# Shorter tail for the attention phase: the last head group's value product, and the order of the final projections and stores

A Trainium2 kernel in raw Bass, reviewed for correctness before it was run.

## The reference

~~~python
import numpy as np
import jax
import jax.numpy as jnp
def _softmax(x, axis=-1):
    return jax.nn.softmax(x, axis=axis)
def _gelu(x):
    return jax.nn.gelu(x, approximate=True)
def _silu(x):
    return jax.nn.silu(x)
def _sigmoid(x):
    return jax.nn.sigmoid(x)
def _layernorm(x, axis=-1, eps=1e-05):
    m = jnp.mean(x, axis=axis, keepdims=True)
    v = jnp.var(x, axis=axis, keepdims=True)
    return (x - m) / jnp.sqrt(v + eps)
def _scatter_add(tgt, idx, src, axis=0):
    return tgt.at[idx].add(src)
def _segment_sum(src, seg, n):
    return jax.ops.segment_sum(src, seg, n)
kernel_name = 'mk_xattn_seq_d1_seqx_r2_14dead'
def setup_inputs(seed: int=0):
    np.random.seed(seed)
    _w = jnp.asarray
    def _rec_inputs():
        import jax
        import jax.numpy as jnp
        _rk = jax.random.key(seed)
        x = -0.0001233 + 1 * jax.random.normal(jax.random.fold_in(_rk, 1), (32, 512, 640), jnp.float32)
        _lenS = 512 - jax.random.randint(jax.random.fold_in(_rk, 7), (32,), 0, max(1, 512 // 4) + 1, jnp.int32)
        _lenS2 = 77 - jax.random.randint(jax.random.fold_in(_rk, 8), (32,), 0, max(1, 77 // 4) + 1, jnp.int32)
        _ctx_2048P = jax.random.normal(jax.random.fold_in(_rk, 11), (32, 16, 1024), jnp.float32)
        _ctx_2048c = jax.random.dirichlet(jax.random.fold_in(_rk, 511), 0.3 * jnp.ones((16,), jnp.float32), (32, 77))
        _ctx_2048t = jnp.einsum('bsk,bkd->bsd', _ctx_2048c, _ctx_2048P)
        _ctx_2048t = _ctx_2048t * jax.lax.rsqrt(jnp.mean(jnp.square(_ctx_2048t)) + 1e-12) * 0.953939
        ctx_2048 = 0.00266749 + 0.998873 * (_ctx_2048t + 0.3 * jax.random.normal(jax.random.fold_in(_rk, 611), (32, 77, 1024), jnp.float32))
        return (x, ctx_2048)
    x, ctx_2048 = _rec_inputs()
    def _L0_xattn_setup():
        import jax, jax.numpy as jnp
        import numpy as np
        B, S, C = (2, 2048, 640)
        CA = 1024
        HEADS = 20
        HD = C // HEADS
        N_TXT, N_OBJ, N_OTH, N_IP = (77, 4, 4, 16)
        SCALE_OBJ = SCALE_OTH = SCALE_IP = 1.0
        RESCALE = 1.0
        def _heads(x):
            b, l, _ = x.shape
            return x.reshape(b, l, HEADS, HD).transpose(0, 2, 1, 3)
        def _merge(x):
            b, h, l, d = x.shape
            return x.transpose(0, 2, 1, 3).reshape(b, l, h * d)
        def _sdpa(q, k, v):
            scale = 1.0 / np.sqrt(HD).astype(np.float32)
            s = jnp.einsum('bhqd,bhkd->bhqk', q, k) * scale
            p = jax.nn.softmax(s, axis=-1)
            return jnp.einsum('bhqk,bhkd->bhqd', p, v)
        key = jax.random.key(seed)
        ks = jax.random.split(key, 16)
        g = lambda k, shp, fan: jax.random.normal(k, shp, jnp.float32) / np.sqrt(fan).astype(np.float32)
        return {'hidden_states': jax.random.normal(ks[0], (B, S, C), jnp.float32), 'encoder_hidden_states': jax.random.normal(ks[1], (B, N_TXT + N_OBJ + N_OTH + N_IP, CA), jnp.float32), 'to_q_w': g(ks[2], (C, C), C), 'to_k_w': g(ks[3], (CA, C), CA), 'to_v_w': g(ks[4], (CA, C), CA), 'to_k_object_w': g(ks[5], (CA, C), CA), 'to_v_object_w': g(ks[6], (CA, C), CA), 'to_k_others_w': g(ks[7], (CA, C), CA), 'to_v_others_w': g(ks[8], (CA, C), CA), 'to_k_ip_w': g(ks[9], (CA, C), CA), 'to_v_ip_w': g(ks[10], (CA, C), CA), 'to_out_w': g(ks[11], (C, C), C), 'to_out_b': jnp.zeros((C,), jnp.float32)}
    _L0_xattn_all = _L0_xattn_setup()
    _L0_xattn_in = {k: v for k, v in _L0_xattn_all.items() if k in ('to_q_w', 'to_k_w', 'to_v_w', 'to_k_object_w', 'to_v_object_w', 'to_k_others_w', 'to_v_others_w', 'to_k_ip_w', 'to_v_ip_w', 'to_out_w', 'to_out_b')}
    del _L0_xattn_all
    return {'x': x, 'ctx_2048': ctx_2048, 'L0_xattn_to_q_w': _L0_xattn_in['to_q_w'], 'L0_xattn_to_k_w': _L0_xattn_in['to_k_w'], 'L0_xattn_to_v_w': _L0_xattn_in['to_v_w'], 'L0_xattn_to_k_object_w': _L0_xattn_in['to_k_object_w'], 'L0_xattn_to_v_object_w': _L0_xattn_in['to_v_object_w'], 'L0_xattn_to_k_others_w': _L0_xattn_in['to_k_others_w'], 'L0_xattn_to_v_others_w': _L0_xattn_in['to_v_others_w'], 'L0_xattn_to_k_ip_w': _L0_xattn_in['to_k_ip_w'], 'L0_xattn_to_v_ip_w': _L0_xattn_in['to_v_ip_w'], 'L0_xattn_to_out_w': _L0_xattn_in['to_out_w'], 'L0_xattn_to_out_b': _L0_xattn_in['to_out_b']}
def reference(x, ctx_2048, L0_xattn_to_q_w, L0_xattn_to_k_w, L0_xattn_to_v_w, L0_xattn_to_k_object_w, L0_xattn_to_v_object_w, L0_xattn_to_k_others_w, L0_xattn_to_v_others_w, L0_xattn_to_k_ip_w, L0_xattn_to_v_ip_w, L0_xattn_to_out_w, L0_xattn_to_out_b):
    import jax
    import jax.numpy as jnp
    def _L0_xattn_ref(hidden_states, encoder_hidden_states, to_q_w, to_k_w, to_v_w, to_k_object_w, to_v_object_w, to_k_others_w, to_v_others_w, to_k_ip_w, to_v_ip_w, to_out_w, to_out_b):
        import jax, jax.numpy as jnp
        import numpy as np
        B, S, C = (2, 2048, 640)
        CA = 1024
        HEADS = 20
        HD = C // HEADS
        N_TXT, N_OBJ, N_OTH, N_IP = (77, 4, 4, 16)
        SCALE_OBJ = SCALE_OTH = SCALE_IP = 1.0
        RESCALE = 1.0
        def _heads(x):
            b, l, _ = x.shape
            return x.reshape(b, l, HEADS, HD).transpose(0, 2, 1, 3)
        def _merge(x):
            b, h, l, d = x.shape
            return x.transpose(0, 2, 1, 3).reshape(b, l, h * d)
        def _sdpa(q, k, v):
            scale = 1.0 / np.sqrt(HD).astype(np.float32)
            s = jnp.einsum('bhqd,bhkd->bhqk', q, k) * scale
            p = jax.nn.softmax(s, axis=-1)
            return jnp.einsum('bhqk,bhkd->bhqd', p, v)
        residual = hidden_states
        end = N_TXT
        ehs_txt = encoder_hidden_states[:, :end]
        ehs_obj = encoder_hidden_states[:, end:end + N_OBJ]
        ehs_oth = encoder_hidden_states[:, end + N_OBJ:end + N_OBJ + N_OTH]
        ehs_ip = encoder_hidden_states[:, end + N_OBJ + N_OTH:]
        q = _heads(hidden_states @ to_q_w)
        h_txt = _sdpa(q, _heads(ehs_txt @ to_k_w), _heads(ehs_txt @ to_v_w))
        h_obj = _sdpa(q, _heads(ehs_obj @ to_k_object_w), _heads(ehs_obj @ to_v_object_w))
        h_oth = _sdpa(q, _heads(ehs_oth @ to_k_others_w), _heads(ehs_oth @ to_v_others_w))
        h_ip = _sdpa(q, _heads(ehs_ip @ to_k_ip_w), _heads(ehs_ip @ to_v_ip_w))
        out = _merge(h_txt) + SCALE_OBJ * _merge(h_obj) + SCALE_OTH * _merge(h_oth) + SCALE_IP * _merge(h_ip)
        out = out @ to_out_w + to_out_b
        out = (out + residual) / RESCALE
        return out
    x = _L0_xattn_ref(x, ctx_2048, L0_xattn_to_q_w, L0_xattn_to_k_w, L0_xattn_to_v_w, L0_xattn_to_k_object_w, L0_xattn_to_v_object_w, L0_xattn_to_k_others_w, L0_xattn_to_v_others_w, L0_xattn_to_k_ip_w, L0_xattn_to_v_ip_w, L0_xattn_to_out_w, L0_xattn_to_out_b)
    return x
_drawn_inputs = setup_inputs
def setup_inputs(seed=0):
    import zlib
    import numpy as np
    out = dict(_drawn_inputs(seed))
    spreads = {'L0_xattn_to_out_b': (0.0, 0.1)}
    factors = {}
    for name, (base, spread) in spreads.items():
        noise = np.random.default_rng([zlib.crc32(name.encode()), seed]).standard_normal(out[name].shape)
        drawn = base * np.exp(spread * noise) if base else spread * noise
        out[name] = jnp.asarray(drawn.astype(out[name].dtype))
    for name, factor in factors.items():
        out[name] = (out[name] * factor).astype(out[name].dtype)
    return out
~~~

## The kernel before

This version passed the check below.

~~~python
import concourse.bass as bass
from concourse import mybir
from contextlib import ExitStack
F32, F32R = mybir.dt.float32, mybir.dt.float32r
ALU = mybir.AluOpType
ACT = mybir.ActivationFunctionType
AX = mybir.AxisListType
B, S, C = 32, 512, 640
N_TXT, CA = 77, 1024
HD = 32
P = 128
CC = C // P
KC = CA // P
QT = S // P
HG = P // HD
GK = HG * N_TXT
SQ = 32
KB = -(-N_TXT // SQ)
ROW = (HG - 1) * N_TXT + KB * SQ + 1
CQ = C // (P // SQ)
CK = CA // (P // SQ)
SCALE = HD ** -0.5
TOK = B * N_TXT
HALF = C // 2
DMA = 16
TB = 256
BLOCKS = -(-TOK // TB)
LAST = TOK - (BLOCKS - 1) * TB
WSLOTS = 8
BANKS = 8
OUTS = 4
CTILES = TB // P
def orders(*steps):
    return [[(word[0], int(word[1:] or 0)) for word in step.split()] for step in steps]
TENSOR = orders("S Q0 Q1 Q2 Q3 Q4 P3 V",
                "S Q0 Q1 Q2 Q3 Q4 P4 V",
                "S Q0 Q1 Q2 Q3 Q4 O0 V",
                "S Q0 Q1 Q2 Q3 Q4 O1 V",
                "S O2 Q0 Q1 Q2 Q3 Q4 V")
SCALAR = orders("S0 S1 S2 S3 D3 V",
                "S0 S1 S2 S3 V",
                "S0 S1 S2 S3 V",
                "S0 S1 S2 S3 E0 X0 X1 X2 X3 X4 V",
                "S0 S1 S2 S3 E1 E2 V")
VECTOR = orders("M W Z0 R0 Q R1 T0 Z1 R2 T1 R3 T2 Z2 T3 P3",
                "M W Z3 R0 Q R1 T0 Y0 R2 T1 R3 T2 Y1 T3 P4",
                "M W Z4 R0 Q R1 T0 Y2 R2 T1 R3 T2 Y3 T3 O0",
                "M W Y4 R0 Q R1 T0 R2 T1 R3 T2 T3 X0 X1 O1",
                "M X2 X3 X4 W R0 R1 T0 O2 R2 T1 Q R3 T2 T3")
POOL = orders(*["N0 N1 N2 N3"] * CC)
XT = 3
def tokens_of(j):
    return LAST if j == BLOCKS - 1 else TB
def cross_attention(nc, x, ctx, wq, wk, wv, wo, bias, out):
    k_scratch = nc.dram_tensor("k_scratch", (C, TOK), F32, kind="Internal").ap()
    v_scratch = nc.dram_tensor("v_scratch", (TOK, C), F32, kind="Internal").ap()
    p_scratch = nc.dram_tensor("p_scratch", (2, KB, P, HG * P), F32, kind="Internal").ap()
    with ExitStack() as stack:
        def sbuf(name, shape, dtype=F32):
            return stack.enter_context(nc.sbuf_tensor(name, shape, dtype))
        kept = {
            "x_raw": sbuf("x_raw", [P, 2, S // SQ, CQ]),
            "wq": sbuf("wq_split", [P, 2, CC, C], F32R),
            "wo": sbuf("wo_split", [P, 2, CC, C], F32R),
        }
        x_loaded = stack.enter_context(nc.semaphore("x_loaded"))
        x_v = x.rearrange("b (n q) (i c) -> b i q n c", q=SQ, i=P // SQ)
        out_v = out.rearrange("b (n q) (i c) -> b i q n c", q=SQ, i=P // SQ)
        project_context(nc, ctx, wq, wk, wv, wo, kept, k_scratch, v_scratch, x_v, x_loaded)
        attend(nc, x_v, bias, out_v, kept, k_scratch, v_scratch, p_scratch, x_loaded)
def project_context(nc, ctx, wq, wk, wv, wo, kept, k_scratch, v_scratch, x_v, x_loaded):
    with ExitStack() as stack:
        def sbuf(name, shape, dtype=F32):
            return stack.enter_context(nc.sbuf_tensor(name, shape, dtype))
        def sem(name):
            return stack.enter_context(nc.semaphore(name))
        I = P // SQ
        wq_s, wo_s = kept["wq"], kept["wo"]
        stage = kept["x_raw"][:, :, :, :].rearrange("p a n c -> p (a n c)").rearrange("p (w c) -> p w c", c=C)
        wk_s = sbuf("wk_split", [P, 2, KC, C], F32R)
        wv_s = sbuf("wv_split", [P, 2, KC, C], F32R)
        ctx_raw = sbuf("ctx_raw", [P, 2, TB // SQ, CK])
        ctx_turned = sbuf("ctx_turned", [P, 2, 2, TB])
        ctx_t = [sbuf(f"ctx_t{i}", [P, 2, KC, TB], F32R) for i in range(2)]
        kv_out = sbuf("kv_out", [P, OUTS, HALF])
        bank = [stack.enter_context(nc.psum_tensor(f"p1_bank{i}", [P, 512], F32)) for i in range(BANKS)]
        LOADS = ([(wk, k, 2) for k in range(0, KC, 2)] + [(wv, k, 2) for k in range(0, KC, 2)]
                 + [(wq, 0, 2), (wq, 2, 2), (wq, 4, 1)] + [(wo, 0, 2), (wo, 2, 2), (wo, 4, 1)])
        CHUNKS = [(load, dram, k0 + k) for load, (dram, k0, count) in enumerate(LOADS) for k in range(count)]
        WK, WV, WQ, WO = (range(a, b) for a, b in
                          ((0, KC), (KC, 2 * KC), (2 * KC, 2 * KC + CC), (2 * KC + CC, 2 * KC + 2 * CC)))
        SPLIT_INTO = [wk_s] * KC + [wv_s] * KC + [wq_s] * CC + [wo_s] * CC
        def staged(n):
            chunk = stage[:, n % WSLOTS, :]
            return chunk.rearrange("p (i k s) -> p k i s", i=I, s=SQ) if n in WO else chunk
        def split_part(n, part):
            chunk = SPLIT_INTO[n][:, part, CHUNKS[n][2], :]
            return chunk.rearrange("p (k i s) -> p k i s", i=I, s=SQ) if n in WO else chunk
        w_loaded = [sem(f"w_loaded{i}") for i in range(len(LOADS))]
        w_high, w_split = sem("w_high"), sem("w_split")
        first_loaded = [sem(f"first_loaded{i}") for i in range(2)]
        c_loaded = [sem(f"c_loaded{i}") for i in range(2)]
        t_turned, t_high, t_split = sem("t_turned"), sem("t_high"), sem("t_split")
        unit_done, unit_copied = sem("unit_done"), sem("unit_copied")
        unit_stored = [sem(f"unit_stored{i}") for i in range(OUTS)]
        ctx_v = ctx.rearrange("(n q) (i c) -> i q n c", q=SQ, i=I)
        TU = KC // 2
        VU = CTILES * 2
        def v_units(j):
            return [(t0, min(P, tokens_of(j) - t0), hf) for t0 in range(0, tokens_of(j), P) for hf in range(2)]
        def first_unit(kind, j):
            if j < 2:
                return CC * j if kind == "K" else 2 * CC + VU * j
            return (CC + VU) * j + (CC if kind == "V" else 0)
        block = stack.enter_context(nc.Block())
        @block.sync
        def _(sp):
            def load_block(j):
                if j >= 2:
                    sp.wait_ge(t_turned, TU * (j - 1))
                n0, n1 = j * TB // SQ, (j * TB + tokens_of(j)) // SQ
                for i in range(I):
                    sp.dma_start(ctx_raw[i * SQ:(i + 1) * SQ, j % 2, 0:n1 - n0, :], ctx_v[i][:, n0:n1, :])\
                      .then_inc(c_loaded[j % 2], DMA)
            def load_weights(which):
                for load in which:
                    dram, k0, count = LOADS[load]
                    n = CHUNKS.index((load, dram, k0))
                    if n + count > WSLOTS:
                        sp.wait_ge(w_split, n + count - WSLOTS)
                    w0 = n % WSLOTS
                    if dram is wo:
                        for w in range(count):
                            sp.dma_start(stage[:, (n + w) % WSLOTS, :], wo[(k0 + w) * P:(k0 + w + 1) * P, :])\
                              .then_inc(w_loaded[load], DMA)
                    else:
                        rows = dram.rearrange("(i k s) c -> i s k c", i=I, s=SQ)
                        for i in range(I):
                            sp.dma_start(stage[i * SQ:(i + 1) * SQ, w0:w0 + count, :], rows[i][:, k0:k0 + count, :])\
                              .then_inc(w_loaded[load], DMA)
            def load_first_half(half):
                c0 = half * CK // 2
                for i in range(I):
                    sp.dma_start(ctx_raw[i * SQ:(i + 1) * SQ, 0, :, c0:c0 + CK // 2],
                                 ctx_v[i][:, 0:TB // SQ, c0:c0 + CK // 2]).then_inc(first_loaded[half], DMA)
            load_first_half(0)
            load_weights(range(0, 2))
            load_first_half(1)
            load_weights(range(2, 4))
            load_block(1)
            load_weights(range(4, 8))
            load_block(2)
            load_weights(range(8, 11))
            load_block(3)
            load_weights(range(11, 14))
            load_block(4)
            sp.wait_ge(w_split, len(CHUNKS))
            for i in range(I):
                sp.dma_start(kept["x_raw"][i * SQ:(i + 1) * SQ, 0, :, :], x_v[0][i]).then_inc(x_loaded, DMA)
            for j in range(5, BLOCKS):
                load_block(j)
        @block.gpsimd
        def _(pool):
            def store_keys(j):
                tokens = tokens_of(j)
                for m in range(CC):
                    n = first_unit("K", j) + m
                    pool.wait_ge(unit_copied, n + 1)
                    pool.dma_start(k_scratch[m * P:(m + 1) * P, bass.ds(j * TB, tokens)],
                                   kv_out[:, n % OUTS, 0:tokens]).then_inc(unit_stored[n % OUTS], DMA)
            def store_values(j):
                for u, (t0, rows, hf) in enumerate(v_units(j)):
                    n = first_unit("V", j) + u
                    pool.wait_ge(unit_copied, n + 1)
                    pool.dma_start(v_scratch[bass.ds(j * TB + t0, rows), hf * HALF:(hf + 1) * HALF],
                                   kv_out[0:rows, n % OUTS, :]).then_inc(unit_stored[n % OUTS], DMA)
            store_keys(0)
            store_keys(1)
            store_values(0)
            store_values(1)
            for j in range(2, BLOCKS):
                store_keys(j)
                store_values(j)
            for i in range(OUTS):
                pool.wait_ge(unit_stored[i], DMA * len(range(i, (CC + VU) * BLOCKS, OUTS)))
        @block.scalar
        def _(act):
            def split_weights(which):
                for n in which:
                    load, dram, _ = CHUNKS[n]
                    act.wait_ge(w_loaded[load], DMA * (LOADS[load][2] if dram is wo else I))
                    nc.scalar.activation(split_part(n, 0), staged(n),
                                         ACT.Copy).then_inc(w_high, 1)
            def context_high(j, u):
                tokens = tokens_of(j)
                if j >= 2:
                    act.wait_ge(unit_done, first_unit("V", j - 2) + VU)
                act.wait_ge(t_turned, TU * j + u + 1)
                nc.scalar.activation(ctx_t[j % 2][:, 0, 2 * u:2 * u + 2, 0:tokens],
                                     ctx_turned[:, u % 2, :, 0:tokens], ACT.Copy).then_inc(t_high, 1)
            def keys_out(j, m):
                n, tokens = first_unit("K", j) + m, tokens_of(j)
                act.wait_ge(unit_done, n + 1)
                if n >= OUTS:
                    act.wait_ge(unit_stored[n % OUTS], DMA * (n // OUTS))
                nc.scalar.activation(kv_out[:, n % OUTS, 0:tokens], bank[n % BANKS][:, 0:tokens],
                                     ACT.Copy, scale=SCALE).then_inc(unit_copied, 1)
            def values_out(j):
                for u, (_, rows, _) in enumerate(v_units(j)):
                    n = first_unit("V", j) + u
                    act.wait_ge(unit_done, n + 1)
                    act.wait_ge(unit_stored[n % OUTS], DMA * (n // OUTS))
                    nc.scalar.activation(kv_out[0:rows, n % OUTS, :], bank[n % BANKS][0:rows, 0:HALF],
                                         ACT.Copy).then_inc(unit_copied, 1)
            for u in range(TU):
                context_high(0, u)
                split_weights(WK[2 * u:2 * u + 2])
            for u in range(TU):
                context_high(1, u)
            for m in range(CC - 1):
                keys_out(0, m)
            split_weights(WV[0:4])
            keys_out(0, CC - 1)
            split_weights(WV[4:8])
            for m in range(CC):
                keys_out(1, m)
            values_out(0)
            for u in range(TU):
                context_high(2, u)
            values_out(1)
            for j in range(2, BLOCKS):
                for m in range(CC):
                    keys_out(j, m)
                    if m < TU and j < BLOCKS - 1:
                        context_high(j + 1, m)
                    if j == 2:
                        split_weights(WQ[m:m + 1])
                    if j == 3:
                        split_weights(WO[m:m + 1])
                values_out(j)
        @block.vector
        def _(dve):
            def split_weights(which):
                for n in which:
                    dve.wait_ge(w_high, n + 1)
                    nc.vector.tensor_tensor(split_part(n, 1), staged(n), split_part(n, 0).bitcast(F32),
                                            ALU.subtract).then_inc(w_split, 1)
            def turn_context(j, u):
                n = tokens_of(j) // SQ
                if j == 0 and u % (TU // 2) == 0:
                    dve.wait_ge(first_loaded[u // (TU // 2)], DMA * I)
                if j > 0 and u == 0:
                    dve.wait_ge(c_loaded[j % 2], DMA * I * ((j + 1) // 2))
                if TU * j + u >= 2:
                    dve.wait_ge(t_split, TU * j + u - 1)
                blocks_in = ctx_raw[:, j % 2, 0:n, 2 * u * SQ:2 * (u + 1) * SQ]
                nc.vector.transpose(ctx_turned[:, u % 2, :, 0:n * SQ].rearrange("p k (n q) -> p k n q", q=SQ),
                                    blocks_in.rearrange("p n (k q) -> p k n q", q=SQ)).then_inc(t_turned, 1)
            def context_low(j, u):
                tokens = tokens_of(j)
                dve.wait_ge(t_high, TU * j + u + 1)
                nc.vector.tensor_tensor(ctx_t[j % 2][:, 1, 2 * u:2 * u + 2, 0:tokens],
                                        ctx_turned[:, u % 2, :, 0:tokens],
                                        ctx_t[j % 2][:, 0, 2 * u:2 * u + 2, 0:tokens].bitcast(F32),
                                        ALU.subtract).then_inc(t_split, 1)
            def next_context(j):
                turn_context(j, 0)
                for u in range(TU):
                    if u + 1 < TU:
                        turn_context(j, u + 1)
                    context_low(j, u)
            for u in range(TU):
                turn_context(0, u)
                context_low(0, u)
                split_weights(WK[2 * u:2 * u + 2])
            next_context(1)
            split_weights(WV)
            next_context(2)
            for j in range(2, BLOCKS):
                for m in range(CC):
                    if m < TU and j < BLOCKS - 1:
                        turn_context(j + 1, m)
                        context_low(j + 1, m)
                    if j == 2:
                        split_weights(WQ[m:m + 1])
                    if j == 3:
                        split_weights(WO[m:m + 1])
        @block.tensor
        def _(pe):
            PASSES = ((0, 0), (1, 0), (0, 1))
            def clear_bank(n):
                if n >= BANKS:
                    pe.wait_ge(unit_copied, n - BANKS + 1)
            def keys_part(j, m, k):
                tokens, n = tokens_of(j), first_unit("K", j) + m
                if k == 0:
                    clear_bank(n)
                if m == 0 and k % 2 == 0:
                    pe.wait_ge(t_split, TU * j + k // 2 + 1)
                for i, (a, b) in enumerate(PASSES):
                    last = nc.tensor.matmul(bank[n % BANKS][:, 0:tokens], wk_s[:, a, k, m * P:(m + 1) * P],
                                            ctx_t[j % 2][:, b, k, 0:tokens], start=k == 0 and i == 0,
                                            stop=k == KC - 1 and i == 2)
                if k == KC - 1:
                    last.then_inc(unit_done, 1)
            def keys(j):
                for m in range(CC):
                    for k in range(KC):
                        keys_part(j, m, k)
            def values(j):
                units = v_units(j)
                if j == 0:
                    pe.wait_ge(w_split, WV[-1] + 1)
                for u, (t0, rows, hf) in enumerate(units):
                    n = first_unit("V", j) + u
                    clear_bank(n)
                    for k in range(KC):
                        for i, (a, b) in enumerate(PASSES):
                            last = nc.tensor.matmul(bank[n % BANKS][0:rows, 0:HALF],
                                                    ctx_t[j % 2][:, a, k, t0:t0 + rows],
                                                    wv_s[:, b, k, hf * HALF:(hf + 1) * HALF],
                                                    start=k == 0 and i == 0, stop=k == KC - 1 and i == 2)
                    last.then_inc(unit_done, 1)
            for k in range(KC):
                pe.wait_ge(w_split, k + 1)
                for m in range(CC):
                    keys_part(0, m, k)
            keys(1)
            values(0)
            values(1)
            for j in range(2, BLOCKS):
                keys(j)
                values(j)
def attend(nc, x_v, bias, out_v, kept, k_scratch, v_scratch, p_scratch, x_loaded):
    with ExitStack() as stack:
        def sbuf(name, shape, dtype=F32):
            return stack.enter_context(nc.sbuf_tensor(name, shape, dtype))
        def sem(name):
            return stack.enter_context(nc.semaphore(name))
        x_raw, wq_s, wo_s = kept["x_raw"], kept["wq"], kept["wo"]
        x_blocks = x_raw[:, 0, :, :]
        x_turned = [x_raw[:, 1, :, :].rearrange("p n c -> p (n c)").rearrange("p (c s) -> p c s", s=S)]
        x_turned += [sbuf(f"x_turned{i}", [P, CC, S]) for i in range(1, XT)]
        out_blocks = sbuf("out_blocks", [P, S // SQ, CQ])
        x_t = sbuf("x_t", [P, 2, CC, S], F32R)
        o_t = [sbuf(f"o_t{i}", [P, 2, CC, S], F32R) for i in range(2)]
        q_t = [sbuf(f"q_t{i}", [P, S]) for i in range(2)]
        turned = [sbuf(f"turned{i}", [P, KB, HG, QT, SQ]) for i in range(2)]
        probs_t = [sbuf(f"probs_t{i}", [N_TXT, P // SQ, HG, P]) for i in range(2)]
        v_sb = sbuf("v_sb", [N_TXT, CC, P])
        probs = sbuf("probs", [P, QT, ROW])
        negmax = sbuf("negmax", [P, 2, QT, HG])
        sums = sbuf("sums", [P, 2, QT, HG])
        rsum = sbuf("rsum", [P, 2, QT, HG])
        k_sb = [sbuf(f"k_sb{i}", [P, CC, N_TXT]) for i in range(2)]
        bias_t = sbuf("bias_t", [P, CC])
        bank = [stack.enter_context(nc.psum_tensor(f"p2_bank{i}", [P, 512], F32)) for i in range(4)]
        s_bank = stack.enter_context(nc.psum_tensor("p2_scores", [P, HG, 512], F32))
        q_bank, pv_bank, fill_bank = bank[0], bank[1], bank[2:4]
        bias_loaded = sem("bias_loaded")
        k_loaded = [sem(f"k_loaded{i}") for i in range(2)]
        v_loaded = [sem(f"v_loaded{i}") for i in range(CC)]
        scores_clear, s_done, max_ready, exp_done = sem("scores_clear"), sem("s_done"), sem("max_ready"), sem("exp_done")
        rsum_ready, probs_ready = sem("rsum_ready"), sem("probs_ready")
        probs_zero, probs_turned, pv_done = sem("probs_zero"), sem("probs_turned"), sem("pv_done")
        probs_written = [sem(f"probs_written{i}") for i in range(2)]
        probs_read = [sem(f"probs_read{i}") for i in range(2)]
        q_done, q_ready = sem("q_done"), sem("q_ready")
        ot_high, ot_ready = sem("ot_high"), sem("ot_ready")
        xt_turned, xt_high, xt_ready = sem("xt_turned"), sem("xt_high"), sem("xt_ready")
        out_done, out_added, out_turned, out_stored = (sem("out_done"), sem("out_added"), sem("out_turned"),
                                                       sem("out_stored"))
        def heads_of(t):
            return probs[:, t, 0:GK].rearrange("p (h k) -> p h k", k=N_TXT)
        def tiles_of(columns):
            return columns.rearrange("p (t i q) -> p t i q", t=QT, q=SQ)
        def rows_of(columns):
            return columns.rearrange("p (i t q) -> p t i q", t=QT, q=SQ)
        def squares_of(t):
            whole = probs[:, t, :]
            return bass.AP(whole.tensor, whole.offset, [whole.ap[0], [N_TXT, HG], [SQ, KB], [1, SQ]])
        TILES = CC * QT
        def batches(body):
            for b in range(B):
                body(b, b % 2, min(b, 2), b == B - 1)
        def steps(order, b, parity, age, last):
            for g in range(CC):
                for kind, k in order[g]:
                    left_out = (kind == "O" and age == 0 or kind in "PZ" and age < 2 or kind in "XY" and last
                                or kind == "V" and age == 0 and g < 2 or kind == "W" and age == 0 and g < 3
                                or kind == "Q" and last and g == CC - 1)
                    if not left_out:
                        yield g, (parity + g) % 2, kind, k
        def before(b, g, parity, lag):
            return (b, g - lag, parity) if g >= lag else (b - 1, CC - lag + g, 1 - parity)
        def after(b, g):
            return (b, g + 1) if g < CC - 1 else (b + 1, 0)
        block = stack.enter_context(nc.Block())
        @block.sync
        def _(sp):
            def load_k(b, parity):
                sp.dma_start(k_sb[parity][:, :, :],
                             k_scratch[:, bass.ds(b * N_TXT, N_TXT)].rearrange("(g p) t -> p g t", p=P))\
                  .then_inc(k_loaded[parity], DMA)
            def load_v(b, g):
                sp.dma_start(v_sb[:, g, :], v_scratch[bass.ds(b * N_TXT, N_TXT), g * P:(g + 1) * P])\
                  .then_inc(v_loaded[g], DMA)
            def store_out(b, i):
                sp.wait_ge(out_turned, CC * (b + 1))
                sp.dma_start(out_v[b][i], out_blocks[i * SQ:(i + 1) * SQ, :, :]).then_inc(out_stored, DMA)
            def write_probs(n, slot):
                sp.wait_ge(probs_turned, QT * (n + 1))
                sp.dma_start(p_scratch[slot].rearrange("k p c -> p k c"),
                             turned[slot][:, :, :, :, :].rearrange("p k h t q -> p k (h t q)"))\
                  .then_inc(probs_written[slot], DMA)
            def read_probs(n, slot):
                sp.wait_ge(probs_written[slot], DMA // 2 * (n - slot) + DMA)
                for k in range(KB):
                    rows = min(SQ, N_TXT - k * SQ)
                    sp.dma_start(probs_t[slot][k * SQ:k * SQ + rows, :, :, :].rearrange("p i h c -> p i (h c)"),
                                 p_scratch[slot, k].rearrange("(i p) c -> p i c", p=SQ)[0:rows])\
                      .then_inc(probs_read[slot], DMA)
            for i in range(P // SQ):
                sp.dma_start(bias_t[i * SQ:(i + 1) * SQ, :], bias.rearrange("(i k s) -> i s k", i=P // SQ, s=SQ)[i],
                             allow_slow_non_contiguous=True)\
                  .then_inc(bias_loaded, DMA)
            load_k(0, 0)
            for g in range(CC):
                load_v(0, g)
            def body(b, parity, age, last):
                for g in range(CC):
                    n, slot = CC * b + g, (parity + g) % 2
                    if n > 2:
                        sp.wait_ge(pv_done, n - 2)
                        if n + 2 < CC * B:
                            load_v(*divmod(n + 2, CC))
                    if not (age == 0 and g == 0):
                        read_probs(n - 1, 1 - slot)
                    if g in (2, 3) and age > 1:
                        store_out(b - 2, 2 * g - 4)
                        store_out(b - 2, 2 * g - 3)
                    if g == 0 and not last:
                        if age > 0:
                            sp.wait_ge(s_done, CC * b)
                        load_k(b + 1, 1 - parity)
                    write_probs(n, slot)
            batches(body)
            sp.wait_ge(pv_done, CC * B - 2)
            read_probs(CC * B - 1, (CC * B - 1) % 2)
            for b in (B - 2, B - 1):
                for i in range(P // SQ):
                    store_out(b, i)
            sp.wait_ge(out_stored, DMA * (P // SQ) * B)
        @block.gpsimd
        def _(pool):
            nc.gpsimd.memset(probs[:, :, GK:ROW], 0.0).then_inc(probs_zero, 1)
            def normalise(b, g, slot, t):
                pool.wait_ge(rsum_ready, TILES * b + QT * g + t + 1)
                nc.gpsimd.tensor_tensor(heads_of(t), heads_of(t),
                                        rsum[:, slot, t, :].unsqueeze(2).to_broadcast([P, HG, N_TXT]),
                                        ALU.mult).then_inc(probs_ready, 1)
            def body(b, parity, age, last):
                for g, slot, kind, k in steps(POOL, b, parity, age, last):
                    normalise(b, g, slot, k)
            batches(body)
        @block.scalar
        def _(act):
            def load_x(b, i):
                act.wait_ge(xt_turned, CC * b)
                act.dma_start(x_blocks[i * SQ:(i + 1) * SQ, :, :], x_v[b][i]).then_inc(x_loaded, DMA)
            def exps(b, g, slot, t):
                if t == 0:
                    act.wait_ge(max_ready, CC * b + g + 1)
                if not (isinstance(b, int) and CC * b + g == 0):
                    act.wait_ge(probs_turned, TILES * b + QT * (g - 1) + t + 1)
                for h in range(HG):
                    last = nc.scalar.activation(heads_of(t)[:, h, :], s_bank[:, h, t * N_TXT:(t + 1) * N_TXT],
                                                ACT.Exp, bias=negmax[:, slot, t, h:h + 1],
                                                accum_out=sums[:, slot, t, h:h + 1])
                last.then_inc(exp_done, 1)
            def ot_high_part(b, g, parity):
                act.wait_ge(pv_done, CC * b + g + 1)
                nc.scalar.activation(o_t[parity][:, 0, g, :], pv_bank[:, :], ACT.Copy).then_inc(ot_high, 1)
            def xt_high_part(b, c):
                act.wait_ge(xt_turned, CC * b + c + 1)
                if not (isinstance(b, int) and b == 0):
                    act.wait_ge(q_done, CC * b)
                nc.scalar.activation(x_t[:, 0, c, :], x_turned[b % XT][:, c, :], ACT.Copy).then_inc(xt_high, 1)
            for c in range(CC):
                xt_high_part(0, c)
            for i in range(P // SQ):
                load_x(1, i)
            def body(b, parity, age, last):
                for g, slot, kind, k in steps(SCALAR, b, parity, age, last):
                    if kind == "S":
                        exps(b, g, slot, k)
                    elif kind == "V":
                        ot_high_part(*before(b, g, parity, 2))
                    elif kind == "X":
                        xt_high_part(b + 1, k)
                    elif kind == "D" and 0 < b < B - 1:
                        load_x(b + 1, k)
                    elif kind == "E" and b + 2 < B:
                        load_x(b + 2, k)
            batches(body)
            for g in (CC - 2, CC - 1):
                ot_high_part(B - 1, g, (B - 1) % 2)
        @block.vector
        def _(dve):
            def maxima(b, g, slot):
                dve.wait_ge(s_done, CC * b + g + 1)
                nc.vector.tensor_reduce(negmax[:, slot, :, :],
                                        s_bank[:, :, 0:QT * N_TXT].rearrange("p h (t k) -> p t h k", k=N_TXT),
                                        AX.X, ALU.max, negate=True).then_inc(max_ready, 1)
            def reciprocals(b, g, slot, t):
                dve.wait_ge(exp_done, TILES * b + QT * g + t + 1)
                nc.vector.reciprocal(rsum[:, slot, t, :], sums[:, slot, t, :]).then_inc(rsum_ready, 1)
            def turn_probs(b, g, slot, t):
                n = CC * b + g
                if isinstance(n, int) and n == 0 and t == 0:
                    dve.wait_ge(probs_zero, 1)
                dve.wait_ge(probs_ready, TILES * b + QT * g + t + 1)
                if t == 0 and not (isinstance(n, int) and n < 2):
                    dve.wait_ge(probs_written[slot], DMA // 2 * (n - slot))
                nc.vector.transpose(turned[slot][:, :, :, t, :].rearrange("p k h q -> p h k q"),
                                    squares_of(t)).then_inc(probs_turned, 1)
            def copy_q(n, slot):
                dve.wait_ge(q_done, n + 1)
                if not (isinstance(n, int) and n < 2):
                    dve.wait_ge(s_done, n - 1)
                nc.vector.tensor_copy(tiles_of(q_t[slot][:, :]), rows_of(q_bank[:, :])).then_inc(q_ready, 1)
            def ot_low_part(b, g, parity):
                dve.wait_ge(ot_high, CC * b + g + 1)
                nc.vector.tensor_tensor(o_t[parity][:, 1, g, :], pv_bank[:, :], o_t[parity][:, 0, g, :].bitcast(F32),
                                        ALU.subtract).then_inc(ot_ready, 1)
            def turn_x(b, c):
                if c == 0:
                    dve.wait_ge(x_loaded, DMA * (P // SQ) * (b + 1))
                nc.vector.transpose(x_turned[b % XT][:, c, :].rearrange("p (n q) -> p n q", q=SQ),
                                    x_blocks[:, :, c * SQ:(c + 1) * SQ]).then_inc(xt_turned, 1)
            def xt_low_part(b, c):
                dve.wait_ge(xt_high, CC * b + c + 1)
                nc.vector.tensor_tensor(x_t[:, 1, c, :], x_turned[b % XT][:, c, :], x_t[:, 0, c, :].bitcast(F32),
                                        ALU.subtract).then_inc(xt_ready, 1)
            def add_output(b, k):
                n = CC * b + k
                if n == 0:
                    dve.wait_ge(bias_loaded, DMA * (P // SQ))
                dve.wait_ge(out_done, n + 1)
                tile = x_turned[b % XT][:, k, :]
                nc.vector.scalar_tensor_tensor(tile, fill_bank[n % 2][:, :], bias_t[:, k:k + 1], tile,
                                               ALU.add, ALU.add).then_inc(out_added, 1)
            def turn_output(b, k):
                dve.wait_ge(out_added, CC * b + k + 1)
                if b > 0:
                    dve.wait_ge(out_stored, DMA * (P // SQ) * b)
                nc.vector.transpose(out_blocks[:, :, k * SQ:(k + 1) * SQ],
                                    x_turned[b % XT][:, k, :].rearrange("p (n q) -> p n q", q=SQ))\
                  .then_inc(out_turned, 1)
            for c in range(CC):
                turn_x(0, c)
            for c in range(CC):
                xt_low_part(0, c)
            copy_q(0, 0)
            def body(b, parity, age, last):
                for g, slot, kind, k in steps(VECTOR, b, parity, age, last):
                    if kind == "M":
                        maxima(b, g, slot)
                    elif kind == "R":
                        reciprocals(b, g, slot, k)
                    elif kind == "T":
                        turn_probs(b, g, slot, k)
                    elif kind == "W":
                        ot_low_part(*before(b, g, parity, 3))
                    elif kind == "Q":
                        copy_q(CC * b + g + 1, 1 - slot)
                    elif kind == "X":
                        xt_low_part(b + 1, k)
                    elif kind == "Y":
                        turn_x(b + 1, k)
                    elif kind == "O":
                        add_output(b - 1, k)
                    elif kind == "P":
                        add_output(b - 2, k)
                    elif kind == "Z":
                        turn_output(b - 2, k)
            batches(body)
            ot_low_part(B - 1, CC - 3, (B - 1) % 2)
            for k in range(3):
                turn_output(B - 2, k)
            add_output(B - 2, 3)
            turn_output(B - 2, 3)
            ot_low_part(B - 1, CC - 2, (B - 1) % 2)
            add_output(B - 2, 4)
            turn_output(B - 2, 4)
            ot_low_part(B - 1, CC - 1, (B - 1) % 2)
            for k in range(CC):
                add_output(B - 1, k)
                turn_output(B - 1, k)
        @block.tensor
        def _(pe):
            PASSES = ((0, 0), (1, 0), (0, 1))
            def project_q(b, g, c):
                if g == 0:
                    pe.wait_ge(xt_ready, CC * b + c + 1)
                if c == 0 and not (isinstance(b, int) and CC * b + g == 0):
                    pe.wait_ge(q_ready, CC * b + g)
                for i, (w, a) in enumerate(PASSES):
                    last = nc.tensor.matmul(q_bank[:, :], wq_s[:, w, c, g * P:(g + 1) * P], x_t[:, a, c, :],
                                            start=c == 0 and i == 0, stop=c == CC - 1 and i == 2)
                if c == CC - 1:
                    last.then_inc(q_done, 1)
            def scores(b, g, slot, parity):
                if g == 0:
                    pe.wait_ge(k_loaded[parity], DMA // 2 * (b - parity) + DMA)
                if not (isinstance(b, int) and CC * b + g == 0):
                    pe.wait_ge(exp_done, TILES * b + QT * g)
                pe.wait_ge(q_ready, CC * b + g + 1)
                pe.sem_inc(scores_clear, 1)
                for t in range(QT):
                    for h in range(HG):
                        rows = slice(h * HD, (h + 1) * HD)
                        last = nc.tensor.matmul(s_bank[:, h, t * N_TXT:(t + 1) * N_TXT],
                                                q_t[slot][rows, t * P:(t + 1) * P], k_sb[parity][rows, g, :],
                                                start=True, stop=True)
                last.then_inc(s_done, 1)
            def sum_values(b, g, slot):
                n = CC * b + g
                pe.wait_ge(v_loaded[g], DMA * (b + 1))
                if not (isinstance(b, int) and n == 0):
                    pe.wait_ge(ot_ready, n)
                pe.wait_ge(probs_read[slot], DMA * KB // 2 * (n - slot) + DMA * KB)
                for h in range(HG):
                    last = nc.tensor.matmul(pv_bank[h * HD:(h + 1) * HD, :], v_sb[:, g, h * HD:(h + 1) * HD],
                                            probs_t[slot][:, :, h, :], start=True, stop=True)
                last.then_inc(pv_done, 1)
            def project_out(b, k, parity):
                n = CC * b + k
                if n >= 2:
                    pe.wait_ge(out_added, n - 1)
                for c in range(CC):
                    if k == 0 and c in (0, CC - 1):
                        pe.wait_ge(ot_ready, CC * b + (CC - 1 if c == 0 else CC))
                    for i, (o, w) in enumerate(PASSES):
                        last = nc.tensor.matmul(fill_bank[n % 2][:, :], wo_s[:, w, c, k * P:(k + 1) * P],
                                                o_t[parity][:, o, c, :], start=c == 0 and i == 0,
                                                stop=c == CC - 1 and i == 2)
                last.then_inc(out_done, 1)
            for c in range(CC):
                project_q(0, 0, c)
            def body(b, parity, age, last):
                for g, slot, kind, k in steps(TENSOR, b, parity, age, last):
                    if kind == "S":
                        scores(b, g, slot, parity)
                    elif kind == "Q":
                        project_q(*after(b, g), k)
                    elif kind == "V":
                        sum_values(*before(b, g, parity, 2)[:2], slot)
                    elif kind == "O":
                        project_out(b - 1, k, 1 - parity)
                    elif kind == "P":
                        project_out(b - 2, k, parity)
            batches(body)
            sum_values(B - 1, CC - 2, (CC * B - 2) % 2)
            project_out(B - 2, 3, (B - 2) % 2)
            sum_values(B - 1, CC - 1, (CC * B - 1) % 2)
            project_out(B - 2, 4, (B - 2) % 2)
            for k in range(CC):
                project_out(B - 1, k, (B - 1) % 2)
_INS = ["x", "ctx_2048", "L0_xattn_to_q_w", "L0_xattn_to_k_w", "L0_xattn_to_v_w", "L0_xattn_to_out_w",
        "L0_xattn_to_out_b"]
def kernel(**inputs):
    import numpy as np
    import concourse.bacc as bacc
    from concourse.bass_utils import run_bass_kernel_spmd
    nc = bacc.Bacc("TRN2", target_bir_lowering=False, num_devices=1)
    arrays = {f"in_{n}": np.ascontiguousarray(inputs[n]) for n in _INS}
    arrays["in_ctx_2048"] = arrays["in_ctx_2048"].reshape(TOK, CA)
    x, ctx, wq, wk, wv, wo, bias = (
        nc.dram_tensor(f"in_{n}", arrays[f"in_{n}"].shape, F32, kind="ExternalInput").ap() for n in _INS)
    out = nc.dram_tensor("out", (B, S, C), F32, kind="ExternalOutput").ap()
    cross_attention(nc, x, ctx, wq, wk, wv, wo, bias, out)
    r = run_bass_kernel_spmd(nc, [arrays], core_ids=[0])
    return r.results[0]["out"]
~~~

## The change

The last head group of the last batch no longer sends its turned probabilities through DRAM. Its values are loaded early into `v_end`, replicated in each 32-partition strip, and 32-row by 32-column matmuls multiply them directly with `turned`, one PSUM bank per query strip in the now idle score banks. The remaining output projections of the batch before are moved ahead of that work on the tensor queue. The final output stores are shared between the sync and scalar queues.

~~~diff
--- before.py
+++ after.py
@@ -15,8 +15,9 @@
 HG = P // HD
 GK = HG * N_TXT
 SQ = 32
 KB = -(-N_TXT // SQ)
+REST = N_TXT - (KB - 1) * SQ
 ROW = (HG - 1) * N_TXT + KB * SQ + 1
 CQ = C // (P // SQ)
 CK = CA // (P // SQ)
 SCALE = HD ** -0.5
@@ -46,8 +47,9 @@
                 "M W Z3 R0 Q R1 T0 Y0 R2 T1 R3 T2 Y1 T3 P4",
                 "M W Z4 R0 Q R1 T0 Y2 R2 T1 R3 T2 Y3 T3 O0",
                 "M W Y4 R0 Q R1 T0 R2 T1 R3 T2 T3 X0 X1 O1",
                 "M X2 X3 X4 W R0 R1 T0 O2 R2 T1 Q R3 T2 T3")
+TENSOR_END = orders("S O2 V O3 O4")
 POOL = orders(*["N0 N1 N2 N3"] * CC)
 XT = 3
 def tokens_of(j):
     return LAST if j == BLOCKS - 1 else TB
@@ -352,13 +354,14 @@
         negmax = sbuf("negmax", [P, 2, QT, HG])
         sums = sbuf("sums", [P, 2, QT, HG])
         rsum = sbuf("rsum", [P, 2, QT, HG])
         k_sb = [sbuf(f"k_sb{i}", [P, CC, N_TXT]) for i in range(2)]
+        v_end = sbuf("v_end", [P, KB, P])
         bias_t = sbuf("bias_t", [P, CC])
         bank = [stack.enter_context(nc.psum_tensor(f"p2_bank{i}", [P, 512], F32)) for i in range(4)]
         s_bank = stack.enter_context(nc.psum_tensor("p2_scores", [P, HG, 512], F32))
         q_bank, pv_bank, fill_bank = bank[0], bank[1], bank[2:4]
-        bias_loaded = sem("bias_loaded")
+        bias_loaded, v_end_loaded = sem("bias_loaded"), sem("v_end_loaded")
         k_loaded = [sem(f"k_loaded{i}") for i in range(2)]
         v_loaded = [sem(f"v_loaded{i}") for i in range(CC)]
         scores_clear, s_done, max_ready, exp_done = sem("scores_clear"), sem("s_done"), sem("max_ready"), sem("exp_done")
         rsum_ready, probs_ready = sem("rsum_ready"), sem("probs_ready")
@@ -378,15 +381,17 @@
             return columns.rearrange("p (i t q) -> p t i q", t=QT, q=SQ)
         def squares_of(t):
             whole = probs[:, t, :]
             return bass.AP(whole.tensor, whole.offset, [whole.ap[0], [N_TXT, HG], [SQ, KB], [1, SQ]])
+        def end_columns(part):
+            return o_t[(B - 1) % 2][:, part, CC - 1, :].rearrange("p (i c) -> p i c", c=P)
         TILES = CC * QT
         def batches(body):
             for b in range(B):
                 body(b, b % 2, min(b, 2), b == B - 1)
         def steps(order, b, parity, age, last):
             for g in range(CC):
-                for kind, k in order[g]:
+                for kind, k in (TENSOR_END[0] if order is TENSOR and last and g == CC - 1 else order[g]):
                     left_out = (kind == "O" and age == 0 or kind in "PZ" and age < 2 or kind in "XY" and last
                                 or kind == "V" and age == 0 and g < 2 or kind == "W" and age == 0 and g < 3
                                 or kind == "Q" and last and g == CC - 1)
                     if not left_out:
@@ -426,14 +431,22 @@
                   .then_inc(bias_loaded, DMA)
             load_k(0, 0)
             for g in range(CC):
                 load_v(0, g)
+            heads = slice((CC - 1) * P, CC * P)
+            for i in range(P // SQ):
+                t0 = (B - 1) * N_TXT
+                sp.dma_start(v_end[i * SQ:(i + 1) * SQ, 0:KB - 1, :],
+                             v_scratch[t0:t0 + (KB - 1) * SQ, heads].rearrange("(k s) c -> s k c", s=SQ))\
+                  .then_inc(v_end_loaded, DMA)
+                sp.dma_start(v_end[i * SQ:i * SQ + REST, KB - 1, :],
+                             v_scratch[t0 + (KB - 1) * SQ:t0 + N_TXT, heads]).then_inc(v_end_loaded, DMA)
             def body(b, parity, age, last):
                 for g in range(CC):
                     n, slot = CC * b + g, (parity + g) % 2
                     if n > 2:
                         sp.wait_ge(pv_done, n - 2)
-                        if n + 2 < CC * B:
+                        if n + 2 < CC * B - 1:
                             load_v(*divmod(n + 2, CC))
                     if not (age == 0 and g == 0):
                         read_probs(n - 1, 1 - slot)
                     if g in (2, 3) and age > 1:
@@ -442,15 +455,15 @@
                     if g == 0 and not last:
                         if age > 0:
                             sp.wait_ge(s_done, CC * b)
                         load_k(b + 1, 1 - parity)
-                    write_probs(n, slot)
+                    if n < CC * B - 1:
+                        write_probs(n, slot)
             batches(body)
-            sp.wait_ge(pv_done, CC * B - 2)
-            read_probs(CC * B - 1, (CC * B - 1) % 2)
-            for b in (B - 2, B - 1):
-                for i in range(P // SQ):
-                    store_out(b, i)
+            for i in range(P // SQ):
+                store_out(B - 2, i)
+            for i in (0, 1):
+                store_out(B - 1, i)
             sp.wait_ge(out_stored, DMA * (P // SQ) * B)
         @block.gpsimd
         def _(pool):
             nc.gpsimd.memset(probs[:, :, GK:ROW], 0.0).then_inc(probs_zero, 1)
@@ -502,10 +515,14 @@
                         load_x(b + 1, k)
                     elif kind == "E" and b + 2 < B:
                         load_x(b + 2, k)
             batches(body)
-            for g in (CC - 2, CC - 1):
-                ot_high_part(B - 1, g, (B - 1) % 2)
+            ot_high_part(B - 1, CC - 2, (B - 1) % 2)
+            act.wait_ge(pv_done, CC * B)
+            nc.scalar.activation(end_columns(0), s_bank[:, :, 0:P], ACT.Copy).then_inc(ot_high, 1)
+            for i in (2, 3):
+                act.wait_ge(out_turned, CC * B)
+                act.dma_start(out_v[B - 1][i], out_blocks[i * SQ:(i + 1) * SQ, :, :]).then_inc(out_stored, DMA)
         @block.vector
         def _(dve):
             def maxima(b, g, slot):
                 dve.wait_ge(s_done, CC * b + g + 1)
@@ -588,13 +605,15 @@
             ot_low_part(B - 1, CC - 3, (B - 1) % 2)
             for k in range(3):
                 turn_output(B - 2, k)
             add_output(B - 2, 3)
+            add_output(B - 2, 4)
             turn_output(B - 2, 3)
             ot_low_part(B - 1, CC - 2, (B - 1) % 2)
-            add_output(B - 2, 4)
+            dve.wait_ge(ot_high, CC * B)
+            nc.vector.tensor_tensor(end_columns(1), s_bank[:, :, 0:P], end_columns(0).bitcast(F32),
+                                    ALU.subtract).then_inc(ot_ready, 1)
             turn_output(B - 2, 4)
-            ot_low_part(B - 1, CC - 1, (B - 1) % 2)
             for k in range(CC):
                 add_output(B - 1, k)
                 turn_output(B - 1, k)
         @block.tensor
@@ -661,11 +680,20 @@
                     elif kind == "P":
                         project_out(b - 2, k, parity)
             batches(body)
             sum_values(B - 1, CC - 2, (CC * B - 2) % 2)
-            project_out(B - 2, 3, (B - 2) % 2)
-            sum_values(B - 1, CC - 1, (CC * B - 1) % 2)
-            project_out(B - 2, 4, (B - 2) % 2)
+            pe.wait_ge(v_end_loaded, DMA * 2 * (P // SQ))
+            pe.wait_ge(probs_turned, TILES * B)
+            pe.sem_inc(scores_clear, 1)
+            for k in range(KB):
+                for h in range(HG):
+                    for i in range(P // SQ):
+                        rows = slice(i * SQ, i * SQ + (SQ if k < KB - 1 else REST))
+                        last = nc.tensor.matmul(s_bank[h * HD:(h + 1) * HD, i, 0:P],
+                                                v_end[rows, k, h * HD:(h + 1) * HD],
+                                                turned[(CC * B - 1) % 2][rows, k, h, :, :],
+                                                start=k == 0, stop=k == KB - 1)
+            last.then_inc(pv_done, 1)
             for k in range(CC):
                 project_out(B - 1, k, (B - 1) % 2)
 _INS = ["x", "ctx_2048", "L0_xattn_to_q_w", "L0_xattn_to_k_w", "L0_xattn_to_v_w", "L0_xattn_to_out_w",
         "L0_xattn_to_out_b"]
~~~

## The check

The check is the build for the chip, then a run in the instruction-level simulator with its race detector on. The run must end, and the outputs must be finite and agree with the reference within bounds. The ways it can end:

A. it passes
B. a data race: two accesses to the same memory (SBUF, PSUM or DRAM) that nothing orders, a PSUM bank conflict among them
C. a semaphore race: a wait that different increments can meet, or an increment or clear that is not ordered with a wait and can change what the wait sees
D. deadlock or hang: instructions wait on each other for ever, whether the build finds the cycle, the simulator stops, or the run times out
E. NaN or inf turns up in an output or on the way
F. wrong values: finite, but they differ from the reference by more than the check allows
G. a read of memory that was never written or still holds another tile's data, or an access out of bounds
H. the build refuses the kernel: no space, an operand or instruction that the hardware rules do not allow, or a check of the builder such as low-precision accumulation
I. the chip stops the program with an error

## The review, before the run

**Layout of the new product.** `copy_q` puts query `i*128 + t*32 + q` on partition `i*32+q` of tile t. So `turned[1][i*32+s, k, h, t, q]` holds key `k*32+s` and that query. Group 159 has slot (1+4)%2 = 1, and `turned[(CC * B - 1) % 2]` agrees. `v_end` strip i holds the same keys for columns 512..639. The result in `s_bank[h*32.., i, 0:128]` is therefore query `i*128+c`, which `end_columns` writes as `(i c)`, the order `pv_bank` had.

**Partial key block.** REST = 13. Rows 13..31 of block 2 hold neighbouring heads' probabilities in `turned` and are unwritten in `v_end`. The slice `SQ if k < KB - 1 else REST` never reads them.

**PSUM accumulation.** Sixteen groups are open at once because k is the outer loop, which makes this the least trusted place. Each group owns one pair of bank i and quadrant h. The Trainium skill's PSUM page says a starting matmul clears written bits over its bank and the quadrants it writes, so no group clears another. Only row tile i writes bank i, so different row tiles never meet in one bank and quadrant.

**Reuse of `s_bank`.** PE waits for `probs_turned` at `TILES * B` = 640. The last turn follows `probs_ready`, `rsum_ready` and `exp_done`, so all score reads are finished. The same wait covers the read of `turned[1]`. ACT reads after `pv_done` 160 and DVE after `ot_high` 160, so the two do not read the banks together. PE then writes only `fill_bank`.

**`v_end`.** Eight DMAs of 16 give 128, and PE waits for `DMA * 2 * (P // SQ)` = 128. It overlays phase one's `kv_out`, whose stores the pool queue awaits at the end of its block. `bias_t` already lay in that region.

**Space.** Phase two now needs about 209,436 bytes per partition; phase one already needs 211,968 and builds. PSUM stays at eight banks.

**Removed transfers.**
- `load_v` for 159 is gone, and nothing waits for it.
- `write_probs(159)` is gone. DVE's last wait on `probs_written[1]` is 8*158 = 1264 = 79 writes (n = 1..157), all still issued.
- `read_probs(158)` is issued at n = 159, giving the 80*48 = 3840 that `sum_values(31,3)` awaits.

**Projection order.**
- `TENSOR_END` runs projections 153 and 154, which need `out_added` 152 and 153. O1 and O2 supply these inside the DVE body.
- DVE's adds of 153 and 154 need `out_done` 154 and 155, both issued before the new product.
- Projections 155 and 156 need `out_added` 154 and 155, which protect both fill banks.

**Possible cycle.** `sum_values(31,3)` needs `ot_ready` 158, which DVE gives first after its body. The product raises `pv_done` to 160, ACT raises `ot_high` to 160, and DVE raises `ot_ready` to 160. `project_out(31,0)` waits for 159 at c = 0 and 160 at c = 4. DVE's `turn_output(30,4)` follows, releasing the SP stores of batch 30. No wait points backwards.

**`o_t[1]`.** Its former readers, batch 29's projections, precede the new product on PE, and ACT waits for `pv_done` 160.

**Stores.** Two SP and two ACT DMAs cover batch 31 on disjoint strips. `out_stored` reaches 16*4*32 = 2048. DVE's wait for 1984 cannot be met by batch 31's increments, because those follow `out_turned` 160, which DVE reaches only after its waits.

**Operands.** FP32 row tiles (`scores`) and FP32 column tiles (`sum_values`) were already accepted. Both operands start on partition 32i, and 128 moving elements match 128 outputs. ACT reading across four banks is new here, but DVE's `maxima` already does so.

**Numerics.** Three fp32 partial sums replace one contraction over 77 keys, which is harmless.

Chances: A 86%, B 4%, C 2%, D 1%, E 1%, F 2%, G 1%, H 3%, I 0%.

Forecast: A

## The result

The version passed the check. It also gave the right result on a Trainium2 chip.

## An earlier try

An earlier version of this change failed with a semaphore race:

~~~text
SemaphoreRace: The program ends on core 0 but no engine of the core is ordered after these semaphore increments. Wait for each on core 0 before the program ends (a plain Pool drain also waits for Pool's own DMAs):
  semaphore $138 v_loaded4: SP (I-4879) (incremented it to 512)
~~~

From that version to this one:

~~~diff
--- before.py
+++ after.py
@@ -445,7 +445,7 @@
                     n, slot = CC * b + g, (parity + g) % 2
                     if n > 2:
                         sp.wait_ge(pv_done, n - 2)
-                        if n + 2 < CC * B:
+                        if n + 2 < CC * B - 1:
                             load_v(*divmod(n + 2, CC))
                     if not (age == 0 and g == 0):
                         read_probs(n - 1, 1 - slot)
~~~

## Which parts matter

Each of these was run through the same check:

- the change without its part at lines 430 to 435 (from `def body(b, parity, age, last):`) of the kernel before: deadlocked ("DeadlockException: Deadlock detected! / simulate(): machine quiescent with 7 timeline(s) still parked — deadlock: /   core 0 I-10594: parked on SemWait { wait: SyncWait { sync_type: semaphore, id: 147, ant_name: Some("pv_done"), wait_mode: sem_ge_imm, wait_value: Some(160), wait_reg: None }, receive_overhead_ns: 8 }")
- the change without its part at lines 446 to 507 (from `write_probs(n, slot)`) of the kernel before: failed with a data race ("PsumBankConflict: PSUM bank conflict (core 0): Activation READ(p2_bank1) and the earlier DVE READ(p2_bank1) both use PSUM bank 1, partitions 0-31, and nothing orders them: the earlier instruction is DVE instruction #2494 and engine Activation is only synchronized with DVE instructions through #2487. Two engines may not access one 2048-byte PSUM bank within the same 32-partition quadrant at the same time, reads included and whether or not their bytes overlap (here partitions 0-127 on DVE and 0-127 on Activation): the bank is one single-ported RAM per part")
- the change without its part at lines 592 to 667 (from `turn_output(B - 2, 3)`) of the kernel before: failed with a data race ("PsumBankConflict: PSUM bank conflict (core 0): PE WRITE(p2_bank3) and the earlier DVE READ(p2_bank3) both use PSUM bank 3, partitions 0-31, and nothing orders them: the earlier instruction is DVE instruction #2491 and engine PE is only synchronized with DVE instructions through #2487. Two engines may not access one 2048-byte PSUM bank within the same 32-partition quadrant at the same time, reads included and whether or not their bytes overlap (here partitions 0-127 on DVE and 0-127 on PE): the bank is one single-ported RAM per partition and the hardware ")

## Why

The new product leaves out one wait that `sum_values` has, `pe.wait_ge(ot_ready, n)`. That wait protects `pv_bank`, which every other value product reuses. The omission is safe because the new product writes `s_bank[h * HD:(h + 1) * HD, i, 0:P]`, and both readers of its result read `s_bank[:, :, 0:P]`.

The run without lines 446 to 507 shows what this depends on. There ACT kept its old tail and read `pv_bank` (`p2_bank1`) after `pv_done` 160. PE's last order with DVE was `ot_ready` 158, from `ot_low_part(B - 1, CC - 3, (B - 1) % 2)`, which fits the report's "through #2487". Counting on through three turns, two adds and one turn, `ot_low_part(B - 1, CC - 2, (B - 1) % 2)` is #2494, the unordered DVE read that the report names. In the full version that read and ACT's last read use different banks.

The score banks are free by then. PE waits for `pe.wait_ge(probs_turned, TILES * B)`, which is 640, and the last turn follows the normalising, the reciprocals and the exponentials of the last group. ACT then waits for `pv_done` 160 and DVE for `ot_high` 160, so their reads of the same four banks come one after the other.

The projections moved as a set. `TENSOR_END` issues O3 and O4 inside the body, and the old calls in the tail are gone. With lines 592 to 667 left out, both remained. The second `project_out(B - 2, 3, (B - 2) % 2)` has n = 153 and writes `fill_bank[1]`, which is `p2_bank3`. Its wait for `out_added` 152 was met long before, so nothing held it behind `add_output(B - 2, 3)`, which by the same count is #2491. That is the reported conflict.

The early load is required. Eight DMAs of 16 meet PE's wait for 128. Without lines 430 to 435 no DMA raises `v_end_loaded`. In code order that PE wait stands before the matmuls and `last.then_inc(pv_done, 1)`; ACT's `act.wait_ge(pv_done, CC * B)` stands before its copy. So ACT waits for PE, and PE waits for loads that are not in the program. The printed message shows only the wait on `pv_done` 160; the other six parked timelines are not printed.

The load that lost its consumer had to go as well. The earlier try still loaded group 159 into `v_sb`. That brought `v_loaded4` to 32 × 16 = 512, and no engine waited for it, since `sum_values` for that group was gone. The bound `if n + 2 < CC * B - 1:` drops exactly that load.

Inside the product, query strip i goes to bank i and head h to quadrant h, so each of the 16 open groups has its own bank and quadrant. The Trainium skill's PSUM page says a starting matmul clears written bits over the bank and the quadrants it writes, so no group clears another. It also says that different row tiles may not write one bank and quadrant together; here each bank has one row tile. Gathering the strips into one bank at different columns would break this (not run).

The slice ending in `REST` stops before row 13 in the last key block, and no load writes `v_end` from there on. Reading all 32 rows there would bring in whatever those bytes held before (not run).

The evidence does not settle what `pe.sem_inc(scores_clear, 1)` contributes, or whether `write_probs` for the last group could have stayed. Neither was varied alone.

## On a chip

A simulator pass by itself does not show how the row tiles, which may run at the same time, behave on silicon; the Trainium skill's PSUM page gives an error or silently wrong sums when two of them meet in one bank and quadrant, and the code keeps one row tile per bank. The result states that this version was also right on a Trainium2 chip, so that question is answered for the run made there, without figures.

## The review in hindsight

The forecast was right. The steps that decided it were the trace of removed transfers and the projection order. "`load_v` for 159 is gone, and nothing waits for it" closed the very fault of the earlier try, and the `v_end` count of 128 closed the deadlock that appears without the loads.

There is one real gap. The review says "ACT reads after `pv_done` 160 and DVE after `ot_high` 160", which covers only `s_bank`. It never says that the new product drops the `ot_ready` wait, or that `ot_low_part(B - 1, CC - 2, (B - 1) % 2)` may still be reading `pv_bank` when ACT's last copy runs. The choice of banks makes that harmless; the run without the new ACT tail shows the conflict when both reads use one bank.

A small slip: rows 13 to 31 of block 2 hold neighbouring heads' probabilities only for heads 0 to 2. For the last head they hold the zeros from the memset.

## What to carry to other kernels

When a last iteration takes a path of its own, remove with the old consumer every load that fed it alone: in the earlier try one leftover DMA, whose increment no engine waited for, failed the check. If the new path drops a wait, list what that wait protected and confirm that every later reader and writer has moved to other banks or is ordered in another way. When work moves earlier in one queue, delete its old place too, because a repeated write can find its guard already met and run into the reader of the first.
